# A change to a kernel

A Trainium2 kernel in raw Bass. Each change is traced through the code before it is run; then its result is given, and at the end why.

## The inputs

From the reference program:

~~~python
kernel_name = 'mk_vit_tower_d1_tok_img1024_r4_00c221'
~~~

The reference program's inputs, by name, type and shape:

~~~text
x: float32 [64, 3, 84, 84]
L0_tok_pixel_masks: float32 [4, 1, 168, 168]
L0_tok_conv_w: float32 [256, 3, 14, 14]
L0_tok_class_emb: float32 [256]
L0_tok_la_ln_q_g: float32 [256]
L0_tok_la_ln_q_b: float32 [256]
L0_tok_la_wq: float32 [256, 256]
L0_tok_la_ln_kv_g: float32 [256]
L0_tok_la_ln_kv_b: float32 [256]
L0_tok_la_wkv: float32 [256, 512]
L0_tok_la_proj_w: float32 [256, 256]
L0_tok_la_proj_b: float32 [256]
L0_tok_ga_ln_q_g: float32 [256]
L0_tok_ga_ln_q_b: float32 [256]
L0_tok_ga_wq: float32 [256, 256]
L0_tok_ga_ln_kv_g: float32 [256]
L0_tok_ga_ln_kv_b: float32 [256]
L0_tok_ga_wkv: float32 [256, 512]
L0_tok_ga_proj_w: float32 [256, 256]
L0_tok_ga_proj_b: float32 [256]
L0_tok_mod_w: float32 [256, 256]
L0_tok_mod_b: float32 [256]
L0_attn_Wq: float32 [2, 256, 256]
L0_attn_Wk: float32 [2, 256, 256]
L0_attn_Wv: float32 [2, 256, 256]
L0_attn_Wb: float32 [2, 256, 8]
L0_attn_Wo: float32 [2, 256, 256]
L0_attn_onorm_w: float32 [2, 32]
L0_attn_norm1_w: float32 [2, 256]
L0_attn_norm2_w: float32 [2, 256]
L0_attn_Wg: float32 [2, 256, 1408]
L0_attn_Wd: float32 [2, 704, 256]
L0_attn_final_norm_w: float32 [256]
L0_ffn_w_gate: float32 [704, 256]
L0_ffn_w_up: float32 [704, 256]
L0_ffn_w_down: float32 [256, 704]
~~~

## The kernel

This version passes the check below. Parts that the changes do not touch are left out, as marked.

~~~python
from contextlib import ExitStack
import concourse.bass as bass
from concourse import mybir
ALU = mybir.AluOpType
ACT = mybir.ActivationFunctionType
AX = mybir.AxisListType
F32 = mybir.dt.float32
I32 = mybir.dt.int32
P = 128
C = 256
CH = C // P
H = 8
DH = C // H
HP = P // DH
IMGS = 64
SLOTS = 5
NT = IMGS * SLOTS
NW = 4 * IMGS
NP_ = 9
KC, KP = 5, 118
GRP = 3 * P
LAYERS = 2
INTER = 704
FC = 6
HALVES = 2
NG = 20
PJ = 5
NB = NG // 2
EPS_LN, EPS_RMS = 1e-5, 1e-6
SCALE = C ** -0.5
(V_CLS, V_LQG, V_LQB, V_LKG, V_LKB, V_LPB, V_GQG, V_GQB, V_GKG, V_GKB, V_GPB, V_MB, V_N1, V_N2, V_FW,
 V_ON) = (0, 2, 4, 6, 8, 10, 12, 14, 16, 18, 20, 22, 24, 28, 32, 34)
NVEC = 36
T_KV, T_Q, T_PR, T_GQ, T_GKV, T_GP, T_MOD = 0, 1024, 1536, 2048, 2560, 3584, 4096
NTW = 4608
L_Q, L_K, L_VB, L_B, L_O, L_G, L_D = 0, 512, 1024, 1552, 1568, 2080, 4896
NLW = 6432
K_ID, K_BLK, K_AP, K_IC, K_LV = 0, 128, 256, 384, 416
NK = 576
LEVELS = 5
NBW = INTER // 16
ROUND_HALF, ROUND_ONE, ROUND_TWO = 1.5 * 2 ** 22, 1.5 * 2 ** 23, 1.5 * 2 ** 24
TIE_DOWN = 1.0 - 2.0 ** -22
def build(nc, xp, cw_d, vec_d, wt_d, wl_d, wf_d, cst_d, out):
    ctx = ExitStack()
    with ctx:
        def sb(name, shape, dt=F32):
            return ctx.enter_context(nc.sbuf_tensor(name, shape, dt))
# ... lines 49 to 136 left out
        ps = ctx.enter_context(nc.psum_tensor("ps", [P, 8, 512], F32))
        def bank32(b, r):
            return ps[r, b, 0:NT].rearrange("p (g n) -> p g n", n=32)
        def both(x, q):
            return x[32 * q:32 * q + 32, :, :].rearrange("p (a g) n -> p a (g n)", a=2)
# ... lines 142 to 147 left out
        def tw(at):
            return wt[:, at:at + 512].rearrange("p (c n) -> p c n", c=CH)
        def lw(at, n=C, c=CH):
            return wl[:, at:at + c * n].rearrange("p (c n) -> p c n", c=c)
# ... lines 152 to 161 left out
        EACH = {
            "lwa": 16, "lwb": 16, "x": 4, "n_sq": 2, "n_ms": 2, "n_rs": 4, "h": 4, "k_mm": 1, "q2_mm": 1, "bt_mm": 1,
            "v_mm": 1, "silu": 10, "ss_mm": 2, "rkq": 4, "kq": 5, "wbx": 1, "ap_mm": 3, "ap": 3, "y_mm": 2 * LEVELS, "y": 2 * (LEVELS - 1),
            "z_mm": 2 * (LEVELS - 1), "t": 4 * LEVELS, "u1_mm": 2, "u1": 1, "u1_two": 1, "r_mm": 2, "b2": 2, "u2_mm": 2, "u2": 1, "u2_two": 1,
            "o_mm": 1, "osq": 1, "oss": 1, "ors": 2, "on": 1, "o_t": 1, "oT": 3, "wo_mm": 2, "up_mm": FC, "sg": FC,
            "act": FC, "dn_mm": 2,
        }
        S = {n: ctx.enter_context(nc.semaphore("s_" + n)) for n in (*once.split(), *EACH)}
        s_x = [ctx.enter_context(nc.semaphore(f"s_patches{g}")) for g in range(6)]
        s_dq = ctx.enter_context(nc.semaphore("s_quant_step"))
        blk_ = ctx.enter_context(nc.Block())
        def load_layer(sp, l, what):
            if what == 0:
                sp.dma_start(wl[:, 0:L_G], wl_d[l, :, 0:L_G]).then_inc(S["lwa"], 16)
            else:
                sp.dma_start(wl[:, L_G:NLW], wl_d[l, :, L_G:NLW]).then_inc(S["lwb"], 16)
# ... lines 178 to 234 left out
        def rsqrt(act_, out_, in_, sem, eps, scale=1.0, k=None, layer=None):
            nc.scalar.activation(out_, in_, ACT.Ln, bias=eps, scale=scale).then_inc(S[sem], 1)
            act_.wait_ge(S[sem], k if layer is None else EACH[sem] * layer + k)
            nc.scalar.activation(out_, out_, ACT.Exp, scale=-0.5).then_inc(S[sem], 1)
# ... lines 239 to 241 left out
            def square_group(g):
                if g == 3:
                    act_.wait_ge(S["stat_mm"], 1)
                for c in range(CH):
                    act_.wait_ge(S["copied"], 2 * g + c + 1)
                    nc.scalar.activation(sq[:, c, g % 3 * GRP:(g % 3 + 1) * GRP], pecT[:, c, g * GRP:(g + 1) * GRP],
                                         ACT.Square).then_inc(S["squared"], 1)
# ... lines 249 to 258 left out
            def red_sq(hf):
                if hf:
                    act_.wait_ge(S["var_mm"], hf)
                act_.wait_ge(S["centered"], hf + 1)
                nc.scalar.activation(redq[:, :, :], redc[:, :, :], ACT.Square).then_inc(S["csq"], 1)
            def red_rs(hf):
                act_.wait_ge(S["var_mm"], hf + 1)
                if hf:
                    act_.wait_ge(S["lnq"], 4 * hf)
                rsqrt(act_, rsr[:, :], ps[:, 5, 128:256], "rstd", EPS_LN, k=2 * hf + 1)
            def q_copy(hf):
                act_.wait_ge(S["q_mm"], hf + 1)
                nc.scalar.copy(q_sb[:, hf, :], ps[:, 5, 256:512]).then_inc(S["q"], 1)
            def rk_half(hf):
                act_.wait_ge(S["stat_mm"], hf + 1)
                rsqrt(act_, rk[:, hf, :], ps[:, 7 - hf, 0:NP_], "rk", EPS_LN, k=2 * hf + 1)
            def keep_v(un):
                hf, uu = divmod(un, 5)
                n = min(2, NP_ - 2 * uu)
                act_.wait_ge(S["kv_mm"], un + 1)
                nc.scalar.copy(v_sb[:, hf, 2 * uu:2 * uu + n, :],
                               ps[:, 2 + un % 2, 0:n * C].rearrange("p (n c) -> p n c", n=n)
                               ).then_inc(S["v_kept"], 1)
# ... lines 282 to 326 left out
            def norm(l, half):
                act_.wait_ge(S["x"], EACH["x"] * l + 2 + 2 * half)
                nc.scalar.activation(sqx[:, :, :], xT[:, :, :], ACT.Square).then_inc(S["n_sq"], 1)
                act_.wait_ge(S["n_ms"], EACH["n_ms"] * l + half + 1)
                rsqrt(act_, rs[:, :], ps[:, 0, 0:NT], "n_rs", EPS_RMS, k=2 * half + 1, layer=l)
# ... lines 332 to 416 left out
        def _(dve):
            v = nc.vector
            steps = [0]
            def step(ins):
                steps[0] += 1
                ins.then_inc(s_dq, 1)
                dve.wait_ge(s_dq, steps[0])
# ... lines 424 to 428 left out
                def each(x):
                    return x.unsqueeze(2).broadcast_to([p, nb, 16])
# ... lines 431 to 455 left out
            def copy_group(g):
                for c in range(CH):
                    i = 2 * g + c
                    dve.wait_ge(S["conv"], i + 1)
                    v.tensor_copy(pecT[:, c, g * GRP:(g + 1) * GRP], ps[:, i % 4, 0:GRP]).then_inc(S["copied"], 1)
# ... lines 461 to 488 left out
            def red_a(hf):
                cols = slice(hf * P, (hf + 1) * P)
                dve.wait_ge(S["red_mm"], hf + 1)
                v.tensor_scalar(redT[:, :, cols], ps[:, 4, 0:C].rearrange("p (c n) -> p c n", c=2), 1.0 / NP_, None,
                                ALU.mult).then_inc(S["red"], 1)
            def red_b(hf):
                cols = slice(hf * P, (hf + 1) * P)
                dve.wait_ge(S["mean_mm"], hf + 1)
                dve.wait_ge(S["red"], hf + 1)
                v.tensor_tensor(redc[:, :, :], redT[:, :, cols],
                                ps[:, 5, 0:P].unsqueeze(1).broadcast_to([P, CH, P]), ALU.subtract
                                ).then_inc(S["centered"], 1)
            def red_c(hf):
                dve.wait_ge(S["rstd"], 2 * hf + 2)
                dve.wait_ge(S["centered"], hf + 1)
                if hf:
                    dve.wait_ge(S["q_mm"], hf)
                for c in range(CH):
                    v.scalar_tensor_tensor(lnq[:, c, :], redc[:, c, :], vec[:, V_LQG + c:V_LQG + c + 1], rsr[:, :],
                                           ALU.mult, ALU.mult).then_inc(S["lnq"], 1)
                dve.wait_ge(S["lnq"], 4 * hf + 2)
                for c in range(CH):
                    v.tensor_scalar(lnq[:, c, :], lnq[:, c, :], vec[:, V_LQB + c:V_LQB + c + 1], None,
                                    ALU.add).then_inc(S["lnq"], 1)
            ku = [0]
            def k_signal(ins):
                ku[0] += 1
                ins.then_inc(S["k_used"], 1)
            def scores_bias(hf):
                dve.wait_ge(S["q"], hf + 1)
                dve.wait_ge(S["kvb"], 1)
                if ku[0]:
                    dve.wait_ge(S["k_used"], ku[0])
                else:
                    dve.wait_ge(S["u"], 3)
                k_signal(v.tensor_tensor(prod[:, 0, :], q_sb[:, hf, :], kvb[:, 0:C], ALU.mult))
                dve.wait_ge(S["k_used"], ku[0])
                k_signal(v.tensor_reduce(qkb[:, hf, :], prod[:, 0, :].rearrange("p (h d) -> p h d", h=H), AX.X,
                                         ALU.add))
            def scores(un):
                hf, uu = divmod(un, 5)
                n = min(2, NP_ - 2 * uu)
                dve.wait_ge(S["kv_mm"], un + 1)
                dve.wait_ge(S["k_used"], ku[0])
                v.tensor_tensor(prod[:, 0:n, :], ps[:, un % 2, 0:n * C].rearrange("p (n c) -> p n c", n=n),
                                q_sb[:, hf, :].unsqueeze(1).broadcast_to([P, n, C]), ALU.mult
                                ).then_inc(S["k_used"], 1)
                ku[0] += 1
                dve.wait_ge(S["k_used"], ku[0])
                k_signal(v.tensor_reduce(sc[:, hf, 2 * uu:2 * uu + n, :].rearrange("p n h -> p (n h)"),
                                         prod[:, 0:n, :].rearrange("p n (h d) -> p (n h) d", h=H), AX.X, ALU.add))
            def softmax_a(hf):
                def nh(x):
                    return x.unsqueeze(1).broadcast_to([P, NP_, H])
# ... lines 543 to 555 left out
                def nh(x):
                    return x.unsqueeze(1).broadcast_to([P, NP_, H])
# ... lines 558 to 581 left out
            def local(hf):
                dve.wait_ge(S["aggr_t"], hf + 1)
                if hf:
                    dve.wait_ge(S["proj_mm"], hf)
                v.tensor_copy(aggT[:, :, :], ps[:, 4, 0:C].rearrange("p (c n) -> p c n", c=2)).then_inc(S["aggT"], 1)
                dve.wait_ge(S["proj_mm"], hf + 1)
                cols = slice(hf * P, (hf + 1) * P)
                for c in range(CH):
                    v.scalar_tensor_tensor(locT[:, c, cols], ps[:, 5, c * P:(c + 1) * P],
                                           vec[:, V_LPB + c:V_LPB + c + 1], redT[:, c, cols], ALU.add, ALU.add
                                           ).then_inc(S["loc"], 1)
# ... lines 593 to 679 left out
            def normed(l, half, at):
                dve.wait_ge(S["n_rs"], EACH["n_rs"] * l + 2 * half + 2)
                dve.wait_ge(S["x"], EACH["x"] * l + 2 + 2 * half)
                for c in range(CH):
                    w = vec[:, at + 2 * l + c:at + 2 * l + c + 1]
                    v.scalar_tensor_tensor(hT[:, c, :], xT[:, c, :], w, rs[:, :], ALU.mult, ALU.mult
                                           ).then_inc(S["h"], 1)
            def layer(l):
# ... lines 688 to 699 left out
                for i, (pj, n) in enumerate(((0, 2), (2, 2), (4, 1))):
                    b = 4 * (i % 2)
                    dve.wait_ge(S["ap_mm"], EACH["ap_mm"] * l + i + 1)
                    v.tensor_tensor(apm[:, 4 * pj:4 * (pj + n), :].rearrange("p (j h) n -> p h j n", h=HP),
                                    ps[:, b:b + 4, 0:n * P].rearrange("p h (j n) -> p h j n", j=n),
                                    map_.unsqueeze(1).unsqueeze(1).broadcast_to([P, HP, n, P]), ALU.mult
                                    ).then_inc(S["ap"], 1)
                dve.wait_ge(S["kq"], EACH["kq"] * l + 5)
                for lev in range(LEVELS):
# ... lines 709 to 794 left out
        def _(pe):
            mm = nc.tensor.matmul
            def norm_sum(out_, src, weights):
                for c in range(CH):
                    last = mm(out_, weights, src[:, c], start=(c == 0), stop=(c == CH - 1))
                return last
            def conv(g):
                pe.wait_ge(s_x[g], 16)
                for c in range(CH):
                    i = 2 * g + c
                    if i >= 4:
                        pe.wait_ge(S["copied"], i - 3)
                    for k in range(KC):
                        last = mm(ps[:, i % 4, 0:GRP], cwc[:, k, c * P:(c + 1) * P], xg[:, g, k, :],
                                  start=(k == 0), stop=(k == KC - 1))
                    last.then_inc(S["conv"], 1)
            def red(hf):
                pe.wait_ge(S["xsum"], 8 * hf + 8)
                if hf:
                    pe.wait_ge(S["red"], hf)
                for c in range(CH):
                    for k in range(KC):
                        last = mm(ps[:, 4, c * P:(c + 1) * P], cw[:, k, c * P:(c + 1) * P], xs[:, hf, k, :],
                                  start=(k == 0), stop=(k == KC - 1))
                last.then_inc(S["red_mm"], 1)
            def red_mean(hf):
                pe.wait_ge(S["red"], hf + 1)
                if hf:
                    pe.wait_ge(S["q"], hf)
                norm_sum(ps[:, 5, 0:P], redT[:, :, hf * P:(hf + 1) * P], ones[:, :]).then_inc(S["mean_mm"], 1)
            def red_var(hf):
                pe.wait_ge(S["csq"], hf + 1)
                norm_sum(ps[:, 5, P:2 * P], redq[:, :, :], ones[:, :]).then_inc(S["var_mm"], 1)
            def query(hf):
                pe.wait_ge(S["lnq"], 4 * hf + 4)
                for c in range(CH):
                    last = mm(ps[:, 5, C:2 * C], lnq[:, c, :], tw(T_Q)[:, c, :], start=(c == 0), stop=(c == CH - 1))
                last.then_inc(S["q_mm"], 1)
            def stat(hf):
                pe.wait_ge(S["squared"], 6 * hf + 6)
                for t in range(NP_):
                    for c in range(CH):
                        last = mm(ps[:, 7 - hf, t:t + 1], sq[:, c, t * P:(t + 1) * P], ones[:, 0:1],
                                  start=(c == 0), stop=(c == CH - 1))
                last.then_inc(S["stat_mm"], 1)
            def kv(un):
                hf, uu = divmod(un, 5)
                n = min(2, NP_ - 2 * uu)
                if un >= 2:
                    pe.wait_ge(S["k_used"], K_AT[un - 2])
                    pe.wait_ge(S["v_kept"], un - 1)
                for w in range(2):
                    for t in range(n):
                        i = NP_ * hf + 2 * uu + t
                        for c in range(CH):
                            last = mm(ps[:, 2 * w + un % 2, t * C:(t + 1) * C], pecT[:, c, i * P:(i + 1) * P],
                                      wkvg[:, c, w * C:(w + 1) * C], start=(c == 0), stop=(c == CH - 1))
                last.then_inc(S["kv_mm"], 1)
            K_AT = [2 + 2 * (un + 1) + (4 if un >= 5 else 0) for un in range(10)]
            pe.wait_ge(S["cwc"], 3)
            conv(0)
            pe.wait_ge(S["ones"], 1)
            pe.wait_ge(S["vecs"], 16)
            norm_sum(ps[:, 7, 0:1], vec[:, V_CLS:V_CLS + 2].unsqueeze(2), ones[:, :]).then_inc(S["cls_mm"], 1)
            conv(1)
            pe.wait_ge(S["cls_v"], 1)
            norm_sum(ps[:, 7, 8:9], clsv[:, 2:4].unsqueeze(2), ones[:, :]).then_inc(S["cls_mm"], 1)
            pe.wait_ge(S["tokw"], 16)
            for c in range(CH):
                last = mm(ps[:, 6, :], vec[:, V_LKB + c:V_LKB + c + 1].broadcast_to([P, P]), wkv[:, c, :],
                          start=(c == 0), stop=(c == CH - 1))
            last.then_inc(S["kvb_mm"], 1)
            conv(2)
            pe.wait_ge(S["cls_n"], 3)
            pe.wait_ge(S["kvb"], 1)
            for c in range(CH):
                last = mm(ps[:, 6, 0:C], clsv[:, 6 + c:7 + c].broadcast_to([P, P]), tw(T_GQ)[:, c, :],
                          start=(c == 0), stop=(c == CH - 1))
            last.then_inc(S["gq_mm"], 1)
            conv(3)
            pe.wait_ge(S["cls_v"], 3)
            pe.wait_ge(S["cls_c"], 1)
            stat(0)
            red(0)
            red_mean(0)
            conv(4)
            red_var(0)
            conv(5)
            query(0)
            red(1)
            pe.wait_ge(S["wkvg"], 2)
            pe.wait_ge(S["copied"], 12)
            kv(0)
            red_mean(1)
            kv(1)
            red_var(1)
            kv(2)
            query(1)
            pe.wait_ge(S["u"], 2)
            stat(1)
            for un in range(3, 8):
                kv(un)
            def to_channels(hf):
                pe.wait_ge(S["agg"], 2 * hf + 2)
                if hf:
                    pe.wait_ge(S["aggT"], hf)
                else:
                    pe.wait_ge(S["red"], 2)
                for c in range(CH):
                    last = nc.tensor.transpose(ps[:, 4, c * P:(c + 1) * P], agg[:, c * P:(c + 1) * P], ident)
                last.then_inc(S["aggr_t"], 1)
            def project(hf):
                pe.wait_ge(S["aggT"], hf + 1)
                if hf:
                    pe.wait_ge(S["loc"], 2 * hf)
                else:
                    pe.wait_ge(S["q"], 2)
                for j in range(CH):
                    for c in range(CH):
                        last = mm(ps[:, 5, j * P:(j + 1) * P], tw(T_PR)[:, c, j * P:(j + 1) * P], aggT[:, c, :],
                                  start=(c == 0), stop=(c == CH - 1))
                last.then_inc(S["proj_mm"], 1)
            to_channels(0)
            kv(8)
            project(0)
            kv(9)
            to_channels(1)
            project(1)
            pe.wait_ge(S["loc"], 4)
            pe.wait_ge(S["k_used"], K_AT[8])
            norm_sum(ps[:, 0, 0:NW], locT[:, :, :], ones[:, :]).then_inc(S["ga_mean"], 1)
            pe.wait_ge(S["k_used"], K_AT[9])
            pe.wait_ge(S["v_kept"], 10)
            pe.wait_ge(S["ga_sq"], 1)
            norm_sum(ps[:, 1, 0:NW], lga2[:, :, :], ones[:, :]).then_inc(S["ga_var"], 1)
            pe.wait_ge(S["rk"], 4)
            for j in range(CH):
                for c in range(CH):
                    last = mm(ps[:, 6, j * NW:(j + 1) * NW], tw(T_MOD)[:, c, j * P:(j + 1) * P], locT[:, c, :],
                              start=(c == 0), stop=(c == CH - 1))
            last.then_inc(S["mod_mm"], 1)
            pe.wait_ge(S["ga_n"], 4)
            pe.wait_ge(S["u"], 4)
            for j in range(CH):
                for c in range(CH):
                    last = mm(ps[:, 2, j * NW:(j + 1) * NW],
                              ux[:, c, HP * j:HP * (j + 1), :].rearrange("p h d -> p (h d)"), lga[:, c, :],
                              start=(c == 0), stop=(c == CH - 1))
            last.then_inc(S["ga_s"], 1)
            for j in range(CH):
                for c in range(CH):
                    last = mm(ps[:, 3, j * NW:(j + 1) * NW], gwkv[:, c, C + j * P:C + (j + 1) * P], lga[:, c, :],
                              start=(c == 0), stop=(c == CH - 1))
            last.then_inc(S["ga_gv"], 1)
            pe.wait_ge(S["wq"], 6)
            pe.wait_ge(S["aggT"], 2)
            pe.wait_ge(S["loc"], 4)
            for i in range(9):
                b = 4 + i % 2
                if i >= 2:
                    pe.wait_ge(S["wqT"], i - 1)
                if i < 6:
                    for k in range(min(4, 22 - 4 * i)):
                        r, c = 2 * i + k // 2, k % 2
                        last = nc.tensor.transpose(ps[:, b, k * P:(k + 1) * P], wf[:, r * C + c * P:r * C + c * P + P],
                                                   ident)
                else:
                    for k in range(4):
                        kk, nn = 2 * (i - 6) + k // 2, k % 2
                        at = 4 * INTER + nn * INTER + kk * P
                        w = min(P, INTER - kk * P)
                        last = nc.tensor.transpose(ps[0:w, b, k * P:(k + 1) * P], wf[:, at:at + w], ident)
                last.then_inc(S["wq_t"], 1)
            pe.wait_ge(S["ga_agg"], 3)
            for j in range(CH):
                for c in range(CH):
                    last = mm(ps[:, 7, j * IMGS:(j + 1) * IMGS], tw(T_GP)[:, c, j * P:(j + 1) * P], gag[:, c, :],
                              start=(c == 0), stop=(c == CH - 1))
            last.then_inc(S["ga_proj"], 1)
            pe.wait_ge(S["h0"], 4)
            norm_sum(ps[:, 0, 0:NT], hT0[:, :, :], ones[:, :]).then_inc(S["x_mean"], 1)
            pe.wait_ge(S["x_sq"], 1)
            norm_sum(ps[:, 1, 0:NT], sqx[:, :, :], ones[:, :]).then_inc(S["x_var"], 1)
            pe.wait_ge(S["wqT"], 10)
            pe.wait_ge(S["x_rs"], 1)
            def norm(l, half):
                pe.wait_ge(S["n_sq"], EACH["n_sq"] * l + half + 1)
                norm_sum(ps[:, 0, 0:NT], sqx[:, :, :], ones[:, :]).then_inc(S["n_ms"], 1)
            def keep_clock(bank, n):
                for _ in range(n):
                    mm(ps[:, bank, 0:NT], ones[:, :], cst[:, 0:NT], start=True, stop=True)
            def project_to(bank, w, j):
                for c in range(CH):
                    last = mm(ps[:, bank, 0:NT], w(c, j), hT[:, c, :], start=(c == 0), stop=(c == CH - 1))
                return last
            def layer(l):
                pe.wait_ge(S["lwa"], 16 * l + 16)
                pe.wait_ge(S["consts"], 16)
                if l:
                    pe.wait_ge(S["x"], EACH["x"] * l + 2)
                norm(l, 0)
                pe.wait_ge(S["x"], EACH["x"] * l + 2)
                keep_clock(7, 4)
                pe.wait_ge(S["h"], EACH["h"] * l + 2)
                for at, b, name in ((L_K, 1, "k_mm"), (L_Q, 3, "q2_mm")):
                    for j in range(CH):
                        last = project_to(b + j, lambda c, j: lw(at)[:, c, j * P:(j + 1) * P], j)
                    last.then_inc(S[name], 1)
                pe.wait_ge(S["wbx"], EACH["wbx"] * l + 1)
                for j in range(CH):
                    last = project_to(5 + j, lambda c, j: wbx[:, c, HP * j:HP * (j + 1), :].rearrange(
                        "p h d -> p (h d)"), j)
                last.then_inc(S["bt_mm"], 1)
                pe.wait_ge(S["n_rs"], EACH["n_rs"] * l + 2)
                for bank, at, p in ((7, 0, 0), (0, 0, 1)):
                    for c in range(CH):
                        last = mm(ps[:, bank, at:at + 264], hT[:, c, P * p:P * p + P],
                                  wvb[:, c].rearrange("p j n -> p (j n)"), start=(c == 0), stop=(c == CH - 1))
                for a in range(2):
                    for c in range(CH):
                        last = mm(ps[64 * a:64 * a + 64, 7, 264:396], hT[:, c, NW:NT], wvb[:, c, a, :],
                                  start=(c == 0), stop=(c == CH - 1))
                last.then_inc(S["v_mm"], 1)
                for a in range(2):
                    pe.wait_ge(S["silu"], EACH["silu"] * l + a + 3)
                    for j in range(CH):
                        last = mm(ps[:, 1 + 2 * a + j, 0:NT], blk, kqsq[:, a, j, :], start=True, stop=True)
                    last.then_inc(S["ss_mm"], 1)
                pe.wait_ge(S["silu"], EACH["silu"] * l + 5)
                keep_clock(5, 8)
                pe.wait_ge(S["kq"], EACH["kq"] * l + 4)
                pe.wait_ge(S["silu"], EACH["silu"] * l + 10)
                for pj in range(PJ):
                    if pj == 4:
                        pe.wait_ge(S["ap"], EACH["ap"] * l + 1)
                    for a in range(2):
                        sq_, j = (2 * (pj // 2) + a, pj % 2) if pj < 4 else (4, a)
                        for h in range(HP):
                            r = slice(DH * h, DH * h + DH)
                            at = slice(IMGS * sq_, IMGS * sq_ + IMGS)
                            last = mm(ps[64 * a:64 * a + 64, 4 * (pj // 2 % 2) + h, P * (pj % 2):P * (pj % 2) + P],
                                      kh[r, j, at], kbq[r, :, j, at], start=True, stop=True)
                    if pj != 0 and pj != 2:
                        last.then_inc(S["ap_mm"], 1)
                pe.wait_ge(S["ap"], EACH["ap"] * l + 3)
                pe.wait_ge(S["kq"], EACH["kq"] * l + 5)
                for lev in range(LEVELS):
                    for b in range(2):
                        if lev:
                            pe.wait_ge(S["t"], EACH["t"] * l + 2 * (2 * (lev - 1) + b + 1))
                        for k in range(NB):
                            for q in range(4):
                                r = slice(32 * q, 32 * q + 32)
                                own = slice(32 * (q % 2), 32 * (q % 2) + 32)
                                last = mm(ps[r, b, 32 * k:32 * k + 32], apm[r, NB * b + k, own],
                                          tc_[r, NB * b + k, :] if lev else ic[r, :], start=True, stop=True)
                        last.then_inc(S["y_mm"], 1)
                    for b in range(2):
                        if lev:
                            pe.wait_ge(S["y"], EACH["y"] * l + 2 * (lev - 1) + b + 1)
                            for k in range(NB):
                                for q in range(4):
                                    r = slice(32 * q, 32 * q + 32)
                                    last = mm(ps[r, 2 + b, 32 * k:32 * k + 32], ttc[r, NB * b + k, :],
                                              yc[r, NB * b + k, :], start=True, stop=True)
                            last.then_inc(S["z_mm"], 1)
                def solve(q, rhs):
                    r = slice(32 * q, 32 * q + 32)
                    for g in range(NG):
                        last = mm(ps[r, 4 + g // NB, 32 * (g % NB):32 * (g % NB) + 32], ttc[r, g, :], rhs[r, g, :],
                                  start=True, stop=True)
                    return last
                pe.wait_ge(S["t"], EACH["t"] * l + 4 * LEVELS)
                for a in range(2):
                    solve(2 * a, bv).then_inc(S["u1_mm"], 1)
                for a in range(2):
                    pe.wait_ge(S["u1_two" if a else "u1"], l + 1)
                    for g in range(NG):
                        last = mm(ps[64 * a + 32:64 * a + 64, 6 + g // NB, 32 * (g % NB):32 * (g % NB) + 32],
                                  apm[64 * a:64 * a + 32, g, 32:64], uc[64 * a:64 * a + 32, g, :],
                                  start=True, stop=True)
                    last.then_inc(S["r_mm"], 1)
                for a in range(2):
                    pe.wait_ge(S["b2"], EACH["b2"] * l + a + 1)
                    solve(2 * a + 1, bv).then_inc(S["u2_mm"], 1)
                pe.wait_ge(S["b2"], EACH["b2"] * l + 2)
                for a in range(2):
                    pe.wait_ge(S["u2_two" if a else "u2"], l + 1)
                    r = slice(64 * a, 64 * a + 64)
                    for g in range(NG):
                        last = mm(ps[r, 6 + g // NB, 32 * (g % NB):32 * (g % NB) + 32], apm[r, g, 64:P], uc[r, g, :],
                                  start=True, stop=True)
                last.then_inc(S["o_mm"], 1)
                pe.wait_ge(S["on"], EACH["on"] * l + 1)
                for pj in range(PJ):
                    o_ = ps[:, 1, P * pj:P * pj + P] if pj < 4 else ps[:, 2, 0:P]
                    last = nc.tensor.transpose(o_, osb[:, 4 * pj:4 * pj + 4, :].rearrange("p g n -> p (g n)"), ident)
                last.then_inc(S["o_t"], 1)
                pe.wait_ge(S["oT"], EACH["oT"] * l + 3)
                for j in range(CH):
                    for c in range(CH):
                        last = mm(ps[:, 3 + j, 0:NT], lw(L_O)[:, c, j * P:(j + 1) * P], oT[:, c, :],
                                  start=(c == 0), stop=(c == CH - 1))
                    last.then_inc(S["wo_mm"], 1)
                norm(l, 1)
                pe.wait_ge(S["lwb"], 16 * l + 16)
                pe.wait_ge(S["h"], EACH["h"] * l + 4)
                pe.wait_ge(S["n_rs"], EACH["n_rs"] * l + 3)
                for i in range(FC):
                    if i >= 3:
                        pe.wait_ge(S["act"], EACH["act"] * l + i - 2)
                    if i < FC - 1:
                        project_to(i % 3, lambda c, j: wg[:, c, i * P:(i + 1) * P], 0)
                        last = project_to(3 + i % 3, lambda c, j: wg[:, c, 640 + i * P:640 + (i + 1) * P], 0)
                    else:
                        last = project_to(i % 3, lambda c, j: wg[:, c, 1280:1408], 0)
                    last.then_inc(S["up_mm"], 1)
                pe.wait_ge(S["on"], EACH["on"] * l + 1)
                pe.wait_ge(S["zeros"], 2)
                for j in range(CH):
                    for i in range(FC):
                        if j == 0:
                            pe.wait_ge(S["act"], EACH["act"] * l + i + 1)
                        last = mm(ps[:, 6 + j, 0:NT], wd[:, i, j * P:(j + 1) * P], act[:, i, :],
                                  start=(i == 0), stop=(i == FC - 1))
                    last.then_inc(S["dn_mm"], 1)
            for l in range(LAYERS):
                layer(l)
            pe.wait_ge(S["fin_sq"], 1)
            norm_sum(ps[:, 0, 0:NT], sqx[:, :, :], ones[:, :]).then_inc(S["fin_ms"], 1)
            pe.wait_ge(S["fin_y"], 3)
            for p in range(3):
                n = P if p < 2 else 64
                for c in range(CH):
                    o_ = ps[:, 1, C * p + c * P:C * p + (c + 1) * P] if p < 2 else ps[0:64, 2, c * P:(c + 1) * P]
                    last = nc.tensor.transpose(o_, hT0[:, c, P * p:P * p + n], ident)
            last.then_inc(S["h1_t"], 1)
            pe.wait_ge(S["xq"], 1)
            for p in range(3):
                n = P if p < 2 else 64
                for c in range(CH):
                    o_ = ps[:, 3, C * p + c * P:C * p + (c + 1) * P] if p < 2 else ps[:, 4, 64 * c:64 * c + 64]
                    last = nc.tensor.transpose(o_, xn[0:n, p, c * P:(c + 1) * P], ident[0:n, 0:n])
            last.then_inc(S["xq_t"], 1)
            pe.wait_ge(S["xqT"], 2)
            pe.wait_ge(S["h1"], 2)
            for p in range(3):
                n = P if p < 2 else 64
                if p == 2:
                    pe.wait_ge(S["hh"], 1)
                b = 4 * (p % 2)
                for w in range(4):
                    for c in range(CH):
                        last = mm(ps[0:n, b + w, 0:352], xqT[:, c, P * p:P * p + n],
                                  wguT[:, c, 352 * w:352 * w + 352], start=(c == 0), stop=(c == CH - 1))
                last.then_inc(S["gu_mm"], 1)
            pe.wait_ge(S["hh"], 3)
            for p in range(3):
                n = P if p < 2 else 64
                pe.wait_ge(S["hq"], p + 1)
                for k in range(FC):
                    w = min(P, INTER - k * P)
                    at = k * n
                    o_ = ps[0:w, 2 * p, at:at + n] if k < 4 else ps[0:w, 2 * p + 1, at - 4 * n:at - 3 * n]
                    last = nc.tensor.transpose(o_, hh[0:n, p, k * P:k * P + w], ident[0:n, 0:n])
                last.then_inc(S["hq_t"], 1)
                pe.wait_ge(S["hqT"], 3 * p + 3)
                if p == 2:
                    pe.wait_ge(S["outs"], 1)
                for k in range(FC):
                    w = min(P, INTER - k * P)
                    last = mm(ps[0:n, 6 + p % 2, 0:C], hqT[0:w, k, P * p:P * p + n], wdT[0:w, k, :],
                              start=(k == 0), stop=(k == FC - 1))
                last.then_inc(S["out_mm"], 1)
def constants():
    import numpy as np
    i = np.arange(P)
    s, t = i[:, None], i[None, :]
    c = np.zeros((P, NK), np.float32)
    c[:, K_ID:K_ID + P] = s == t
    c[:, K_BLK:K_BLK + P] = s // 32 == t // 32
    c[:, K_AP:K_AP + 64] = -1.0 * (s % 64 < t[:, 0:64])
    c[:, K_AP + 64:K_AP + P] = s % 64 <= t[:, 0:64]
    r, j = (i % 32)[:, None], np.arange(32)[None, :]
    c[:, K_IC:K_IC + 32] = r == j
    for lev in range(LEVELS):
        b = 1 << lev
        c[:, K_LV + 32 * lev:K_LV + 32 * lev + 32] = (r // (2 * b) == j // (2 * b)) & (r // b % 2 == 1) & (j // b % 2 == 0)
    return c
def kernel(**inputs):
    import numpy as np
    import concourse.bacc as bacc
    from concourse.bass_utils import run_bass_kernel_spmd
    def a(name):
        return np.asarray(inputs[name])
    def rows(w, chunks):
        return w.reshape(chunks, P, -1).transpose(1, 0, 2).reshape(P, -1)
    x = a("x").reshape(IMGS, 3, 2, 3, 14, 2, 3, 14).transpose(1, 4, 7, 2, 3, 6, 5, 0).reshape(588, 6, GRP)
    xp = np.zeros((KC * KP, 6, GRP), np.float32)
    xp[:588] = x
    xp = xp.reshape(KC, KP, 6, GRP).transpose(2, 1, 0, 3)
    cw = np.zeros((KC * KP, C), np.float32)
    cw[:588] = a("L0_tok_conv_w").reshape(C, 588).T
    cw = cw.reshape(KC, KP, C).transpose(1, 0, 2)
    def vector(w):
        return w.reshape(CH, P).T
    t = "L0_tok_"
    cols = [vector(a(t + n)) for n in ("class_emb", "la_ln_q_g", "la_ln_q_b", "la_ln_kv_g", "la_ln_kv_b", "la_proj_b",
                                       "ga_ln_q_g", "ga_ln_q_b", "ga_ln_kv_g", "ga_ln_kv_b", "ga_proj_b", "mod_b")]
    for n in ("norm1_w", "norm2_w"):
        cols += [vector(a("L0_attn_" + n)[l]) for l in range(LAYERS)]
    cols.append(vector(a("L0_attn_final_norm_w")))
    cols += [np.tile(a("L0_attn_onorm_w")[l], HP)[:, None] for l in range(LAYERS)]
    vec = np.concatenate(cols, 1)
    wt = np.concatenate([rows(a(t + n), CH) for n in ("la_wkv", "la_wq", "la_proj_w", "ga_wq", "ga_wkv", "ga_proj_w",
                                                      "mod_w")], 1)
    layers = []
    for l in range(LAYERS):
        wq, wk, wv, wb, wo, wg, wd = (a("L0_attn_" + n)[l] for n in ("Wq", "Wk", "Wv", "Wb", "Wo", "Wg", "Wd"))
        wvb = np.concatenate([wv[:, 0:P], wb[:, 0:4], wv[:, P:C], wb[:, 4:8]], 1)
        wg = np.concatenate([wg[:, 0:640], wg[:, 704:1344], wg[:, 640:704], wg[:, 1344:1408]], 1)
        wdp = np.concatenate([wd[0:640], np.zeros((64, C), np.float32), wd[640:704]], 0)
        layers.append(np.concatenate([rows(w, len(w) // P) for w in (wq, wk, wvb, wb, wo, wg, wdp)], 1))
    wl = np.stack(layers)
    f = "L0_ffn_"
    wf = np.concatenate([rows(np.concatenate([a(f + "w_gate"), a(f + "w_up")], 0), 11), rows(a(f + "w_down"), CH)], 1)
    arrays = {"in_patches": xp, "in_conv": cw, "in_vectors": vec, "in_tok": wt, "in_layers": wl, "in_ffn": wf,
              "in_constants": constants()}
    nc = bacc.Bacc("TRN2", target_bir_lowering=False, num_devices=1)
    args = []
    for name, arr in arrays.items():
        arrays[name] = np.ascontiguousarray(arr)
        args.append(nc.dram_tensor(name, arr.shape, F32, kind="ExternalInput").ap())
    out = nc.dram_tensor("out", (IMGS, SLOTS, C), F32, kind="ExternalOutput").ap()
    build(nc, *args, out)
    r = run_bass_kernel_spmd(nc, [arrays], core_ids=[0])
    return r.results[0]["out"]
~~~

## The check

Each version is built for the chip and then run in the instruction-level simulator with its race detector on. The run must end, and the outputs must be finite and agree with the reference within bounds. A version can fail by a data race, a semaphore race, a deadlock, NaN or inf, wrong values, a read of memory that it has not written, or a refusal by the build. The simulator fills memory that was never written with NaN and refuses most reads of bytes that still belong to an earlier tile.

## Change 1, to the kernel above

~~~diff
--- before.py
+++ after.py
@@ -1036,6 +1036,8 @@
                                       kh[r, j, at], kbq[r, :, j, at], start=True, stop=True)
                     if pj != 0 and pj != 2:
                         last.then_inc(S["ap_mm"], 1)
+                pe.wait_ge(S["ap"], EACH["ap"] * l + 2)
+                keep_clock(6, 4)
                 pe.wait_ge(S["ap"], EACH["ap"] * l + 3)
                 pe.wait_ge(S["kq"], EACH["kq"] * l + 5)
                 for lev in range(LEVELS):
@@ -1049,6 +1051,7 @@
                                 last = mm(ps[r, b, 32 * k:32 * k + 32], apm[r, NB * b + k, own],
                                           tc_[r, NB * b + k, :] if lev else ic[r, :], start=True, stop=True)
                         last.then_inc(S["y_mm"], 1)
+                        keep_clock(6, 1)
                     for b in range(2):
                         if lev:
                             pe.wait_ge(S["y"], EACH["y"] * l + 2 * (lev - 1) + b + 1)
@@ -1058,6 +1061,7 @@
                                     last = mm(ps[r, 2 + b, 32 * k:32 * k + 32], ttc[r, NB * b + k, :],
                                               yc[r, NB * b + k, :], start=True, stop=True)
                             last.then_inc(S["z_mm"], 1)
+                            keep_clock(6, 1)
                 def solve(q, rhs):
                     r = slice(32 * q, 32 * q + 32)
                     for g in range(NG):
~~~

### Trace

1. Hunk 1, in the PE `layer(l)` after the `ap_mm` loop: adds `pe.wait_ge(S["ap"], EACH["ap"] * l + 2)` and `keep_clock(6, 4)`, four writes of `ps[:, 6, 0:320]` reading `ones` and `cst[:, 0:320]`. Hunk 2: one such write after each `y_mm` increment, two per level. Hunk 3: one after each `z_mm` increment, inside `if lev:`. No new buffer, semaphore or increment. Added per layer: 4 + 2*5 + 2*4 = 22 matmuls.

2. Hunk 1, wait value. DVE issues `ap` three times per layer, each with `.then_inc(S["ap"], 1)`, over `ps[:, b:b + 4, 0:n * P]` with `b = 4 * (i % 2)`: i=0 banks 0-3, i=1 banks 4-7, i=2 banks 0-3. Does `3l + 2` cover the read of bank 6? Layer 0: value 2 is the completion of i=1, which reads 4-7. Layer 1: value 5, likewise. The Trainium skill states VectorE's queue is strict FIFO, and each increment fires on completion of its instruction. The third multiply cannot supply count 2 in place of the second. The existing wait for `3l + 3` follows, so the values rise.

3. Can the new wait hang? i=1 needs `ap_mm` = 3l+2. PE increments `ap_mm` at pj=1, 3 and 4, all issued before the new wait. pj=4 waits for `ap` 3l+1, which needs only pj=1. Nothing that DVE needs for i=1 sits behind the new wait on the PE queue.

4. Which `ap` matmuls touch bank 6? `4 * (pj // 2 % 2) + h`: pj 2 and 3 give 4-7, while pj 0, 1 and 4 give 0-3. So i=1 holds the last `ap` result in bank 6, and its data is in `apm` before the overwrite.

5. The new write covers columns 0:320, wider than the 0:256 that `ap_mm` writes. Could an older value in 256:320 still be wanted? Bank 6 earlier held `bt_mm` (`5 + j`, j=1), columns 0:320, written with the `wbx` weights. The PE waits for `kq` 5l+4 and `silu` 10l+10 before pj=0. The instructions that read `bt` are left out (layer). The printed use is `kbq[r, :, j, at]`, and pj=4 uses `at` = 256:320 there, so the operand for the last slot must already be complete before the `ap` matmuls. What is the fifth `kq`? Its body is left out; the printed v results lie in banks 7 and 0, not 6. Nothing printed wants bank 6's tail later.

6. Operands: `keep_clock` already runs on banks 7 and 5 of the same layer with the same `ones` and `cst`, after `pe.wait_ge(S["consts"], 16)`. `NT` = 320 is below `NK` = 576 and fits a 512-column bank. The output is fp32 in PSUM from SBUF operands. Legal.

7. Hunk 2, levels. y writes `ps[r, b, ...]`, banks 0 and 1; z writes `2 + b`, banks 2 and 3. Lev 0: y b=0, one write on 6, y b=1, one write on 6, no z. Lev 2: y, 6, y, 6, z, 6, z, 6. Lev 4 is the same, and the last z is followed by a write on 6. Does a dummy `start=True` clear bits of an open group? `first_mm` acts on its own 2 KiB bank only, and no y or z matmul lies in bank 6; each is a single start/stop group anyway.

8. Does the increment still cover the right matmul? `last.then_inc(S["y_mm"], 1)` precedes `keep_clock`, whose loop does not rebind the outer `last`. The same holds for `z_mm`. DVE work on y starts without waiting for the dummy; it reads another bank.

9. The next user of bank 6: `solve` writes `4 + g // NB`, banks 4 and 5. `r_mm` writes `6 + g // NB` at partitions 32:64 and 96:128, after waits on `u1` and `u1_two`. Could a full-array dummy overlap these row-tile writes in bank 6? The dummies precede the `u1_mm` matmuls, the Trainium skill says MATMULs complete in program order, and `u1` is produced from `u1_mm`'s result. Every r matmul has `start=True`, so no dummy value is added. `o_mm` and `dn_mm` likewise restart bank 6 later.

10. Could DVE or ACT touch bank 6 between `ap` i=1 and `r_mm`? The level body is left out (layer). The printed PE stream puts no useful data in bank 6 in that span; its products are in banks 0-3, then 4-5.

11. Weighing: the riskiest access is the first dummy write into bank 6 against DVE's i=1 read, and `pe.wait_ge(S["ap"], EACH["ap"] * l + 2)` closes it. Later dummies stay ordered before `r_mm` on the PE. No race, hang or value change follows from the printed lines; the forecast is that the check passes, the left-out level body being the remaining doubt.

Verdict before the run: it passes the check (chance of passing: 93 in 100).

### Result

The version passed the check.

## Why change 1 passed

A near version failed with a data race:

~~~text
PsumBankConflict: PSUM bank conflict (core 0): PE WRITE(ps) and the earlier DVE READ(ps) both use PSUM bank 6, partitions 0-31, and nothing orders them: the earlier instruction is DVE instruction #200 and engine PE is only synchronized with DVE instructions through #199.
Prior Instruction I-878 : DVE TensorTensor wait:S[s_ap_mm]>=2 out=[dt.float32@big_set+1024:[[11520, 128], [128, 4], [512, 2], [1, 128]]] in=[dt.float32@ps_set+2048:[[4096, 128], [512, 4], [1, 256]], dt.float32@cst_set+256:[[576, 128], [0, 4], [0, 2], [1, 128]]] op=AluOpType.mult  update:S[s_ap]++1
[cut]
~~~

From that version to this one:

~~~diff
--- before.py
+++ after.py
@@ -1037,5 +1037,6 @@
                     if pj != 0 and pj != 2:
                         last.then_inc(S["ap_mm"], 1)
-                keep_clock(6, 6)
+                pe.wait_ge(S["ap"], EACH["ap"] * l + 2)
+                keep_clock(6, 4)
                 pe.wait_ge(S["ap"], EACH["ap"] * l + 3)
                 pe.wait_ge(S["kq"], EACH["kq"] * l + 5)
@@ -1051,5 +1052,5 @@
                                           tc_[r, NB * b + k, :] if lev else ic[r, :], start=True, stop=True)
                         last.then_inc(S["y_mm"], 1)
-                        keep_clock(6, 2)
+                        keep_clock(6, 1)
                     for b in range(2):
                         if lev:
@@ -1061,5 +1062,5 @@
                                               yc[r, NB * b + k, :], start=True, stop=True)
                             last.then_inc(S["z_mm"], 1)
-                            keep_clock(6, 2)
+                            keep_clock(6, 1)
                 def solve(q, rhs):
                     r = slice(32 * q, 32 * q + 32)
~~~

The place most easily broken is the first added write into PSUM bank 6. In the `ap` loop on DVE, i=1 has `b = 4 * (i % 2)` = 4 and reads `ps[:, b:b + 4, 0:n * P]`, banks 4 to 7, columns 0:256. `keep_clock(6, 4)` writes bank 6, columns 0:320, on PE. The line that orders them is `pe.wait_ge(S["ap"], EACH["ap"] * l + 2)`: the second `ap` increment of the layer is the completion of that read.

The near version had `keep_clock(6, 6)` with no such wait before it. PE had by then waited only for `3l + 1` (at pj=4), which covers i=0. The message names this pair: a PE write against DVE I-878, `wait:S[s_ap_mm]>=2`, whose input offset 2048 is bank 4 and spans four banks; PE was synchronized with DVE only through #199, and the read is #200.

The rule is in the message and on the PSUM skill page: two engines on one bank and quadrant must be ordered.

The later dummies follow that wait on the same queue. The printed PE products of the levels lie in banks 0 to 3. The change from 6 to 4 and from 2 to 1 dummies alters only the count.

On a chip. No chip run of this version is shown, and a pass in the simulator leaves that open.

The trace in hindsight. The forecast was right. Step 2 decided it: count `3l + 2` is the completion of the bank 4-7 read. Steps 1, 3, 4, 7 and 8 recount correctly: `ap_mm` rises at pj 1, 3 and 4, and 4 + 10 + 8 = 22 dummies per layer. Steps 5 and 10 rested on left-out DVE and ACT lines (layer); step 5 inferred from `kbq` that the `bt` reads in bank 6 were finished. The pass settles those two doubts for the simulator: no unseen reader of bank 6 collides there.

To carry over. When a filler matmul is added to a PSUM bank, find the last access of that bank, read or write, by each other engine and check that PE's waits cover that access's completion, not only the one before it.
